# A change to a kernel

A Trainium2 kernel in raw Bass. Each change is traced through the code before it is run; then its result is given, and at the end why.

## The inputs

The reference program's inputs, by name, type and shape:

~~~text
x: float32 [2, 512, 512]
ctx_768: float32 [2, 8192, 384]
L0_xattn_Wq: float32 [512, 512]
L0_xattn_bq: float32 [512]
L0_xattn_Wk: float32 [384, 512]
L0_xattn_bk: float32 [512]
L0_xattn_Wv: float32 [384, 512]
L0_xattn_bv: float32 [512]
L0_xattn_W1: float32 [512, 1024]
L0_xattn_b1: float32 [1024]
L0_xattn_W2: float32 [1024, 512]
L0_xattn_b2: float32 [512]
L0_attn_ln1_g: float32 [512]
L0_attn_ln1_b: float32 [512]
L0_attn_ln2_g: float32 [512]
L0_attn_ln2_b: float32 [512]
L0_attn_rms_w: float32 [512]
L0_attn_in_proj_w: float32 [512, 1024]
L0_attn_conv_w: float32 [512, 4]
L0_attn_conv_b: float32 [512]
L0_attn_x_proj_w: float32 [512, 96]
L0_attn_dt_proj_w: float32 [64, 512]
L0_attn_dt_proj_b: float32 [512]
L0_attn_A_log: float32 [512, 16]
L0_attn_D_param: float32 [512]
L0_attn_out_proj_w: float32 [512, 512]
L0_attn_ffn_w1: float32 [512, 2048]
L0_attn_ffn_b1: float32 [2048]
L0_attn_ffn_w2: float32 [2048, 512]
L0_attn_ffn_b2: float32 [512]
L0_ffn_W_fc: float32 [2048, 512]
L0_ffn_b_fc: float32 [2048]
L0_ffn_A_fc: float32 [16, 512]
L0_ffn_B_fc: float32 [2048, 16]
L0_ffn_W_proj: float32 [512, 2048]
L0_ffn_b_proj: float32 [512]
L0_ffn_A_proj: float32 [16, 2048]
L0_ffn_B_proj: float32 [512, 16]
~~~

## The kernel

This version passes the check below. Parts that the changes do not touch are left out, as marked.

~~~python
from contextlib import ExitStack
import numpy as np
import concourse.bass as bass
from concourse import mybir
P = 128
F32 = mybir.dt.float32
F32R = mybir.dt.float32r
ALU = mybir.AluOpType
ACT = mybir.ActivationFunctionType
AX = mybir.AxisListType
NB = 2
NTOK = 512
NT = NTOK // P
D = 512
KD = D // P
SEQ = 8192
CD = 384
KC = CD // P
NH = 16
HD = D // NH
HG = P // HD
NG = NH // HG
CH = 1024
NCH = SEQ // CH
MT = CH // P
BLK = CH // 512
SCALE = 1.0 / float(np.sqrt(HD))
HE = HD + 1
SROWS = 3 * HD + 2
F1 = 2 * D
F2 = 4 * D
# ... lines 32 to 43 left out
NGB = NCH * NG
NGT = NB * NGB
UPG = HG * MT
UNITS = NGT * UPG
A_UNITS = NT * BLK
A_AHEAD = UPG + 9
WORK_BANKS = 2
S_BANK = 2
S_BANKS = 3
DEN_BANK = 5
O_BANK = 6
SIDE_BANK = 7
# ... lines 56 to 61 stand in the diff
SIDE_STEPS = SIDE_SPAN - 1
SIDE_EARLY = 13
TERMS = 3 * KC
VM = 2
PIECES = {"K": TERMS, "V": VM * TERMS}
PIECES_AT = {kind: [range(r * n // SIDE_STEPS, (r + 1) * n // SIDE_STEPS) for r in range(SIDE_STEPS)]
             for kind, n in PIECES.items()}
KS = 3
HIGH_AT = {34: 0, 58: 1}
LOW_AT = {2: (0, 0), 3: (1, 2)}
P_SLOTS = 4
BURST = 2
BURSTS = NGT * MT // BURST
NSUM = 4
RUNS = NGT * MT // NSUM
CHUNK_RUNS = NG * MT // NSUM
ADDS = NSUM - 1
STEPS = (NGT - 1) * UPG + T_LAG + 2
ATTENDED = UNITS - UPG + T_LAG - UPG + 2
TURNED = UNITS + BURST * HG + 2
def lead_in():
    side = [(kind, g, i) for kind, g in (("K", 0), ("K", 1), ("V", 0), ("V", 1)) for i in range(2)] + [("K", 2, 0)]
    a = [("A", n) for n in range(A_AHEAD + SB_AHEAD)]
    first = HG * A_UNITS + 4
    work = a[:first] + [("M", 0)] + a[first:]
    order = [(x, range(PIECES[x[0]])) for x in side[:2]]
    pieces = [(x, n) for x in side[4:7] for n in range(PIECES["V"])]
    share = -(-len(pieces) // (first - 2 - 2 * TERMS))
    for n, x in enumerate(work):
        order.append((x, None))
        if n % 2 == 0 and n // 2 < KD * KD:
            order.append((("Q", n // 2 // KD), range(n // 2 % KD, n // 2 % KD + 1)))
        if n < 2 * TERMS:
            order.append((side[2 + n // TERMS], range(n % TERMS, n % TERMS + 1)))
        elif n < first - 2:
            here = pieces[(n - 2 * TERMS) * share:(n - 2 * TERMS + 1) * share]
            for x in side[4:7]:
                mine = [m for y, m in here if y == x]
                if mine:
                    order.append((x, range(mine[0], mine[-1] + 1)))
        elif n < first - 2 + TERMS:
            r = n - first + 2
            order.append((side[7], range(r * VM, (r + 1) * VM)))
            order.append((side[8], range(r, r + 1)))
    return side, work, order
def work_at(i):
    u, items = i + SB_AHEAD, []
    if u + A_AHEAD < NGT * HG * A_UNITS:
# ... lines 110 to 117 stand in the diff
    g, n = divmod(n, len(SIDE_UNITS))
    if g + SIDE_AHEAD < NGT and r < SIDE_STEPS:
        return (SIDE_UNITS[n][0], g + SIDE_AHEAD, SIDE_UNITS[n][1]), PIECES_AT[SIDE_UNITS[n][0]][r]
    return None
def last_piece(x, pieces):
    return x[0] != "Q" and pieces[-1] == PIECES[x[0]] - 1
def high_at(i):
    u = i + SB_AHEAD
    c, half = u // (NG * UPG) + 1, HIGH_AT.get(u % (NG * UPG))
    return [(c, half, f) for f in range(KC)] if half is not None and c < NB * NCH else []
def low_at(run, n):
    c = run // CHUNK_RUNS + 1
    half, at = LOW_AT.get(run % CHUNK_RUNS, (None, None))
    return (c, half) if at == n and c < NB * NCH else None
# ... lines 132 to 134 left out
for _x in LEAD_WORK + [x for i in range(STEPS) for x in work_at(i)]:
    WORK_POS[_x] = len(WORK_POS)
for _x in LEAD_SIDE + [(k, g, i) for g in range(SIDE_AHEAD, NGT) for k, i in SIDE_UNITS]:
# ... lines 138 to 140 left out
assert WORK_N % WORK_BANKS == 0
# ... lines 142 to 151 left out
FREED = {x: sum(y[0] == x[0] for y in list(SIDE_POS)[:n + 1]) for x, n in SIDE_POS.items()}
# ... lines 153 to 156 left out
PAIRS = NB * S_ALL
# ... lines 158 to 212 left out
def emit(nc, t_in, out):
    with ExitStack() as ctx:
        def sem(name):
            return ctx.enter_context(nc.semaphore(name))
        def sb(name, shape, dt=F32, c=ctx):
            return c.enter_context(nc.sbuf_tensor(name, shape, dt))
        q_rows = nc.dram_tensor("q_rows", (2, P, KD, NTOK), F32, kind="Internal").ap()
        wk_rows = nc.dram_tensor("wk_rows", (NG, P, 2, KC, P), F32, kind="Internal").ap()
        o_rows = nc.dram_tensor("o_rows", (NB, P, NH * NT, HE), F32, kind="Internal").ap()
        bc_rows = nc.dram_tensor("bc_rows", (NB, 2, NS * NTOK), F32, kind="Internal").ap()
# ... lines 223 to 246 left out
        s_var = [sem(f"s_var{b}") for b in range(NB)]
        s_std = [sem(f"s_std{b}") for b in range(NB)]
        s_ready = [sem(f"s_ready{i}") for i in range(8)]
        s_free = [sem(f"s_free{i}") for i in range(8)]
        s_norm = [sem(f"s_norm{b}") for b in range(NB)]
        s_qsplit = sem("s_qsplit")
        s_qs = [sem(f"s_qs{g}") for g in range(NG)]
        s_qsave = sem("s_qsave")
        s_qload = sem("s_qload")
        s_osave = sem("s_osave")
# ... lines 257 to 262 stand in the diff
        s_wfree = sem("s_wfree")
        s_side = sem("s_side")
        s_kfree = sem("s_kfree")
        s_vfree = sem("s_vfree")
        s_kvh = sem("s_kvh")
        s_ks = [sem(f"s_ks{g}") for g in range(NG)]
        s_fin = sem("s_fin")
# ... lines 270 to 275 left out
        s_alpha = sem("s_alpha")
        s_resc = sem("s_resc")
        s_ot = sem("s_ot")
        s_dt = sem("s_dt")
        s_xr = [sem(f"s_xr{b}") for b in range(NB)]
# ... lines 281 to 284 left out
        s_den = sem("s_den")
# ... lines 286 to 299 left out
        s_dA = sem("s_dA")
        s_bx = sem("s_bx")
        s_scan = sem("s_scan")
        s_hc = sem("s_hc")
        s_ysum = sem("s_ysum")
        s_y = sem("s_y")
        s_fin_out = sem("s_fin_out")
# ... lines 307 to 313 stand in the diff
        std = [sb(f"std{b}", [P, NT]) for b in range(NB)]
        msq = [sb(f"msq{b}", [P, NT]) for b in range(NB)]
        negA = sb("negA", [P, KD, NS])
        qstat = sb("qstat", [P, 2, 4])
        qmax = sb("qmax", [P, Q_PARTS])
        warm = sb("warm", [P, 1])
        COL = {}
# ... lines 321 to 327 left out
        def bank(w):
            return ps[:, UNIT_BANK[w], :]
        att = ExitStack()
        qs = sb("qs", [P, NH, NTOK], F32R, att)
        Wkg = sb("Wkg", [P, 2, KC, P], F32R, att)
        Wvh = sb("Wvh", [P, KC, D], F32R, att)
        with ExitStack() as c:
            Wv = sb("Wv", [P, KC, D], c=c)
        Wvl = sb("Wvl", [P, KC, D], F32R, att)
        Oacc = sb("Oacc", [P, NH * NT, HE], c=att)
        m_run = sb("m_run", [P, NH * NT], c=att)
        with ExitStack() as c:
            sb("first_keys", [P, (KS - 1) * HG, CH], F32R, c)
            Wkh = sb("Wkh", [P, KC, D], F32R, c)
            with ExitStack() as lo:
                Wk = sb("Wk", [P, KC, D], c=lo)
            Wkl = sb("Wkl", [P, KC, D], F32R, c)
        ks = sb("ks", [P, KS * HG, CH], F32R, att)
        KH = sb("KH", [P, CH], F32R, att)
        KL = sb("KL", [P, CH], F32R, att)
        cTh = sb("cTh", [P, KC, CH], F32R, att)
        with ExitStack() as c:
            cT = sb("cT", [P, KC, CH], c=c)
        cTl = sb("cTl", [P, KC, CH], F32R, att)
        V = sb("V", [P, 2, MT, 2 * HG * HD], c=att)
        qscope = ExitStack()
        Wq = sb("Wq", [P, KD, D], c=qscope)
        xin = sb("xin", [P, NT, D], c=qscope)
        xq = sb("xq", [P, NT, D], c=qscope)
        xqT = sb("xqT", [P, KD, NTOK], c=qscope)
        QH = sb("QH", [P, KD, NTOK], F32R, qscope)
        QL = sb("QL", [P, KD, NTOK], F32R, qscope)
        qscope.close()
        pf = sb("pf", [P, P_SLOTS, HG * NTOK], c=att)
        psum = sb("psum", [P, 2, HG * NTOK], c=att)
        ot = sb("ot", [P, NTOK], c=att)
        dt_ = sb("dt_", [P, NTOK], c=att)
        pm = sb("pm", [P, HG * NT, BLK + 1], c=att)
# ... lines 366 to 372 stand in the diff
        def place(name, at, shape, dt=F32):
            with ExitStack() as c:
                if at:
                    sb("below_" + name, [P, at], mybir.dt.uint8, c)
                return sb(name, shape, dt, c)
        def pair(name, at, shape, dt=F32):
            return [place(f"{name}{b}", at + 8 * K * b, shape, dt) for b in range(NB)]
        x_res = pair("x_res", 0, [P, NT, D])
        tn = pair("tn", 16 * K, [P, NT, D])
# ... lines 382 to 384 left out
        hr = pair("hr", 32 * K, [P, NT, D])
        delta = pair("delta", 32 * K, [P, KD, NTOK])
        tTh = pair("tTh", 32 * K, [P, KD, NTOK], F32R)
        xa = pair("xa", 48 * K, [P, NT, D])
# ... lines 389 to 394 left out
        oin = [place(f"oin{b}", 112 * K + b * (8 * K + 256), [P, NH * NT, HE]) for b in range(NB)]
# ... lines 396 to 398 left out
        w_in = place("w_in", 144 * K, [P, KD, 2 * D])
        w_x = place("w_x", 160 * K, [P, KD, RK + 2 * NS])
        rden = place("rden", 129 * K, [P, NH * NT])
        bv = place("bv", 130 * K, [P, D])
        w_dt = place("w_dt", 162 * K, [RK, D])
        dbc = place("dbc", 164 * K, [RK + 2 * NS, NTOK])
        m1b = place("m1b", 166 * K, [P, 4, D])
        xip = place("xip", 176 * K - 256, [P, KD, NTOK + TAPS])
        xw2 = place("xw2", 184 * K, [P, F1 // P, D])
# ... lines 408 to 410 left out
        w_out = place("w_out", 192 * K, [P, KD, D])
        m3b = place("m3b", 200 * K, [P, 2, D])
        row = place("row", 204 * K, [P, D])
# ... lines 414 to 418 left out
        lBp = place("lBp", 136 * K, [LRS, D])
# ... lines 420 to 425 left out
        lBp_s = place("lBp_s", 198 * K, [LRS, D], F32R)
# ... lines 427 to 432 left out
        def proj_weights(f):
            return qB[f // (F2 // P // 2)][:, f % (F2 // P // 2) * D:(f % (F2 // P // 2) + 1) * D]
# ... lines 435 to 452 left out
        def piece_used(eng, n):
            b, p = divmod(n, PER_BATCH)
            if p < PIECES_1:
                unit_ready(eng, (b, "ffn1", PIECE * p + PIECE - 1))
            elif p < PER_BATCH - 1:
# ... lines 458 to 460 left out
        def work_count(x):
            return WORK_POS[x] + 1
        def work_bank(x):
            return ps[:, WORK_POS[x] % WORK_BANKS, :]
# ... lines 465 to 470 left out
        def keys_of(g, j):
            return g % KS * HG + j
# ... lines 473 to 476 left out
        def _(sp):
# ... lines 478 to 482 left out
            def load_context(c, i):
                half = slice(i * CH // 2, (i + 1) * CH // 2)
                b, at = divmod(c * CH + i * (CH // 2), SEQ)
# ... lines 486 to 493 left out
            sp.wait_ge(s_norm[0], NT)
            load_x(1)
            def next_queries(g):
                sp.wait_ge(s_sb, UPG * (NGB - NG + g + 1))
                for j in range(HG):
                    hi, lo = (q_rows[a, j * HD:(j + 1) * HD, g, :] for a in range(2))
                    for r, src in enumerate((hi, hi, lo)):
                        sp.dma_start(qs[r * HD:(r + 1) * HD, g * HG + j, :].bitcast(F32), src
# ... lines 502 to 508 stand in the diff
                for j in range(HG):
                    hi = KH[j * HD:(j + 1) * HD, :].bitcast(F32)
                    lo = KL[j * HD:(j + 1) * HD, :].bitcast(F32)
                    for r, src in enumerate((hi, lo, hi)):
                        sp.dma_start(ks[r * HD:(r + 1) * HD, keys_of(g, j), :].bitcast(F32), src
                                     ).then_inc(s_ks[g % NG], 16)
            def max_rows(g):
                sp.wait_ge(s_wfree, work_count(("M", g)) + WORK_BANKS)
                for r, src in enumerate((Th, Tl)):
                    sp.dma_start(qs[3 * HD + r:3 * HD + r + 1, g % NG * HG:(g % NG + 1) * HG, :]
# ... lines 519 to 521 left out
            for g in range(NG):
                unit_emptied(sp, (0, "q", g))
                for j in range(HG // 2 if g < 2 else HG):
                    hi = QH[j * HD:(j + 1) * HD, g, :].bitcast(F32)
                    lo = QL[j * HD:(j + 1) * HD, g, :].bitcast(F32)
                    for r, src in enumerate((hi, hi, lo)):
                        sp.dma_start(qs[r * HD:(r + 1) * HD, g * HG + j, :].bitcast(F32), src
# ... lines 529 to 541 left out
            def load_out(b):
                sp.dma_start(oin[b][:], o_rows[b]).then_inc(s_oload[b], 16)
# ... lines 544 to 546 left out
            def first_of_rest():
                sp.wait_ge(s_side, side_count(("V", NGT - 1, 1)))
                sp.dma_start(bv[:].unsqueeze(1), t_in["m1b"][:, 4:5, :]).then_inc(s_w["bv"], 16)
                load_out(0)
                keys_stacked(sp, NGT - 1)
                sp.wait_ge(s_sb, UPG * (NGT - 1))
                for i in range(2):
                    sp.dma_start(xw1[:, i, :, :], t_in["W1"][:, i * F1 // 2:(i + 1) * F1 // 2]
                                 .rearrange("(k p) n -> p k n", p=P)).then_inc(s_w["w1"], 16)
                load_residual(0)
            for g in range(NGT):
# ... lines 558 to 572 stand in the diff
                    sp.wait_ge(s_side, side_count(("K", g + 3, 0)))
                    load_context(g // NG + 1, 0)
                if g % NG == 1 and more:
                    sp.wait_ge(s_side, side_count(("V", g + 2, 1)))
                    load_context(g // NG + 1, 1)
                if g + 1 < NGT:
                    max_rows(g + 1)
                if g == NGT - 2:
                    first_of_rest()
            for g in range(NG):
                save_out(1, g)
            sp.wait_ge(s_osave, 2 * NG * 16)
            load_out(1)
            arrive(sp)
            all_arrived(sp)
            sp.dma_start(xw2[:], t_in["W2"].rearrange("(k p) n -> p k n", p=P)).then_inc(s_w["w2"], 16)
            sp.dma_start(m1b[:], t_in["m1b"][:, 0:4, :]).then_inc(s_w["m1b"], 16)
            sp.dma_start(w_in[:], t_in["in_proj"].rearrange("(k p) n -> p k n", p=P)).then_inc(s_w["in"], 16)
            sp.dma_start(w_x[:], t_in["x_proj"].rearrange("(k p) n -> p k n", p=P)).then_inc(s_w["m2s"], 16)
            sp.dma_start(w_dt[:], t_in["dt_proj"]).then_inc(s_w["m2s"], 16)
            load_residual(1)
            sp.dma_start(m3b[:], t_in["m3b"][:, 0:2, :]).then_inc(s_w["m3b"], 16)
            sp.dma_start(row[:].unsqueeze(1), t_in["m3b"][:, 2:3, :]).then_inc(s_w["row"], 16)
# ... lines 596 to 608 left out
            def load_piece(n):
                b, p = divmod(n, PER_BATCH)
# ... lines 611 to 635 left out
            def load_integers(i, dst, parts):
# ... lines 637 to 640 left out
                for at, part in enumerate(parts):
# ... lines 642 to 660 left out
            sp.dma_start(row[:].unsqueeze(1), t_in["m3b"][:, 3:4, :]).then_inc(s_w["row"], 16)
            for b in range(NB):
                for t in range(NT):
                    sp.wait_ge(s_fin_out, b * NT + t + 1)
                    sp.dma_start(out[b, t * P:(t + 1) * P, :], x_res[b][:, t, :]).then_inc(s_out, 16)
            sp.wait_ge(s_out, NB * NT * 16)
        @block.gpsimd
        def _(pool):
            pool.memset(ident[:], 0.0).then_inc(s_ident, 1)
# ... lines 670 to 692 stand in the diff
                pool.wait_ge(s_chi[i], (c + 1) * KC)
                pool.tensor_tensor(cTl[:, :, part], cT[:, :, part], cTh[:, :, part].bitcast(F32),
                                   ALU.subtract).then_inc(s_clo[i], KC)
            def keep_max(of):
                g = of % NG
                r = slice(g * HG * NT, (g + 1) * HG * NT)
                pool.wait_ge(s_fin, of + 1)
                if of > 0:
                    pool.wait_ge(s_alpha, of)
                pool.tensor_tensor(dm[:], m_run[:, r], mn[:], ALU.subtract).then_inc(s_dm, 1)
                pool.wait_ge(s_dm, of + 1)
                if of // NG == NCH - 1:
# ... lines 705 to 707 left out
                if of + 1 < NGT:
                    if of // NG == NCH - 1 and g == NG - 1:
                        pool.memset(pm[:, :, BLK], LOWEST).then_inc(s_seed, 1)
                    else:
                        n = (of + 1) % NG
                        pool.tensor_copy(pm[:, :, BLK], m_run[:, n * HG * NT:(n + 1) * HG * NT]).then_inc(s_seed, 1)
            pool.wait_ge(s_lowest, 1)
            keep_max(0)
# ... lines 716 to 722 stand in the diff
                    pool.wait_ge(s_den, run - 1)
                for n in range(ADDS):
                    tile = NSUM * run + n + 1
                    pool.wait_ge(s_exp, HG * (tile + 1))
                    before = pf[:, (tile - 1) % P_SLOTS, :] if n == 0 else acc
                    pool.tensor_tensor(acc, before, pf[:, tile % P_SLOTS, :], ALU.add).then_inc(s_sum, 1)
                    pool.wait_ge(s_sum, run * ADDS + (n + 1))
                    if n == 0 and low_at(run, 2):
                        low_context(*low_at(run, 2))
                if run % (MT // NSUM) == 0 and run // (MT // NSUM) + 1 < NGT:
                    keep_max(run // (MT // NSUM) + 1)
            arrive(pool)
            all_arrived(pool)
            for i in range(2):
                pool.wait_ge(s_absmax, i + 1)
                pool.partition_all_reduce(qstat[:, i, 1:2], qstat[:, i, 0:1], P,
                                          bass.bass_isa.ReduceOp.max).then_inc(s_allmax, 1)
        @block.vector
        def _(dve):
            dve.memset(cols[:, COL["eps"][0]:COL["eps"][0] + 1], EPS).then_inc(s_eps, 1)
            for i in range(8):
                dve.memset(stats[0][:, 0, 0:1], 0.0).then_inc(s_free[i], 1)
                dve.wait_ge(s_free[i], 1)
            dve.memset(stats[0][:, 0, 0:1], 0.0).then_inc(s_wfree, WORK_BANKS)
            dve.wait_ge(s_wfree, WORK_BANKS)
# ... lines 748 to 755 left out
            roots = [0] * NB
            def spread_of(b, t, src, rms=False):
# ... lines 758 to 761 left out
                if rms:
                    link(dve.tensor_tensor(var, mean, mean, ALU.mult))
                    dve.tensor_tensor(var, variance, var, ALU.add).then_inc(s_var[b], 1)
                else:
                    dve.tensor_scalar(var, variance, 0.0, None, ALU.add).then_inc(s_var[b], 1)
                roots[b] += 1
                return roots[b]
            def normalise(b, t, n, src, dst, gain=None, shift=None, rms=False, signal=None):
# ... lines 770 to 775 left out
                else:
                    last = dve.tensor_scalar(dst[:, t, :], src[:, t, :], mean, root, ALU.subtract,
                                             ALU.mult)
                    if gain is not None:
                        link(last)
                        link(dve.tensor_tensor(dst[:, t, :], dst[:, t, :], gain, ALU.mult))
                        last = dve.tensor_tensor(dst[:, t, :], dst[:, t, :], shift, ALU.add)
# ... lines 783 to 805 left out
            def queries(b, g):
# ... lines 807 to 810 left out
                dve.tensor_scalar(QH[:, g, :], bank(w), col("bq", g), None, ALU.add
                                  ).then_inc(s_qsplit, 1)
                dve.wait_ge(s_qsplit, b * NG + (g + 1))
                dve.scalar_tensor_tensor(QL[:, g, :], bank(w), col("bq", g), QH[:, g, :].bitcast(F32),
                                         ALU.add, ALU.subtract).then_inc(s_free[UNIT_BANK[w]], 1)
            def low_context(c, i, f):
                part = slice(i * CH // 2, (i + 1) * CH // 2)
# ... lines 818 to 830 left out
            def low_keys(x):
                dve.wait_ge(s_kvh, FREED[x])
                part = slice(x[2] * 512, (x[2] + 1) * 512)
                dve.scalar_tensor_tensor(KL[:, part], ps[:, side_bank(x), :], col("bk", x[1] % NG),
                                         KH[:, part].bitcast(F32), ALU.add, ALU.subtract
# ... lines 836 to 841 left out
            def empty(x):
                dve.wait_ge(s_work, work_count(x))
                src = work_bank(x)
                if x[0] == "A":
                    of, n = divmod(x[1], HG * A_UNITS)
                    dve.tensor_reduce(pm[:, n // BLK, n % BLK:n % BLK + 1], src, AX.X, ALU.max
                                      ).then_inc(s_wfree, 1)
                    if n == HG * A_UNITS - 1:
                        new_max(x, of)
                elif x[0] == "M":
                    rows = src[0:HG * NT, 0:P]
                    dve.tensor_copy(Th[:], rows).then_inc(s_mhalf, 1)
# ... lines 854 to 869 stand in the diff
                if of > 0:
                    dve.wait_ge(s_seed, of)
                dve.tensor_reduce(mn[:], pm[:], AX.X, ALU.max).then_inc(s_fin, 1)
                dve.wait_ge(s_fin, of + 1)
                dve.tensor_scalar(nm[:], mn[:], -1.0, None, ALU.mult).then_inc(s_nm, 1)
            def attended(b):
                dve.wait_ge(s_oload[b], 16)
                link(dve.reciprocal(rden[:].unsqueeze(2), oin[b][:, :, HD:HE]))
                if b == 0:
                    dve.wait_ge(s_w["bv"], 16)
                for t in range(NT):
                    o = oin[b][:].rearrange("p (h t) e -> p h t e", t=NT)[:, :, t, 0:HD]
                    r = rden[:].rearrange("p (h t) -> p h t", t=NT)[:, :, t:t + 1]
                    link(dve.tensor_tensor(tn[b][:, t, :].rearrange("p (h d) -> p h d", h=NH), o,
                                           r.broadcast_to([P, NH, HD]), ALU.mult))
                    dve.tensor_tensor(tn[b][:, t, :], tn[b][:, t, :], bv[:], ALU.add).then_inc(s_norm[b], 1)
            for nth, (x, pieces) in enumerate(LEAD_IN):
# ... lines 887 to 893 left out
                elif x[0] == "Q":
                    if pieces[-1] == KD - 1:
                        queries(1, x[1])
                elif x[0] == "K" and x[1] > 0 and last_piece(x, pieces):
                    low_keys(x)
            for i in range(STEPS):
                if i == ATTENDED:
                    dve.wait_ge(s_sb, UPG * (NGT - 1))
                    attended(0)
                if i == TURNED:
                    dve.wait_ge(s_side, side_count(("V", NGT - 1, 1)))
# ... lines 905 to 919 left out
            def scaled_normal(b, t, n):
# ... lines 921 to 924 left out
                link(dve.tensor_tensor(hr[b][:, t, :], hr[b][:, t, :], m1b[:, 2, :], ALU.add))
            def half_norm(b, h):
                k, second = divmod(h, 2)
                if not second:
                    if k < NT:
                        w = (b, "xw2", k)
                        unit_ready(dve, w)
                        empties(dve.tensor_tensor(x_res[b][:, k, :], x_res[b][:, k, :], bank(w), ALU.add), w)
# ... lines 933 to 943 left out
            def with_bias(b):
                dve.wait_ge(s_xr[b], 16)
                for t in range(NT):
                    last = dve.tensor_tensor(x_res[b][:, t, :], x_res[b][:, t, :], m1b[:, 0, :], ALU.add)
                link(last)
            def add_norm(b):
                for t in range(NT):
                    last = dve.tensor_tensor(xa[b][:, t, :], xa[b][:, t, :], hr[b][:, t, :], ALU.add)
                last.then_inc(s_hr, 1)
                dve.wait_ge(s_hr, b + 1)
            def conv(b, f):
# ... lines 955 to 957 left out
                link(dve.tensor_scalar(xc[b][:, f, :], xip[:, f, 1:1 + NTOK], col("conv_w", f * TAPS),
                                       col("conv_b", f), ALU.mult, ALU.add))
                for j in range(1, TAPS):
                    last = dve.scalar_tensor_tensor(xc[b][:, f, :], xip[:, f, 1 + j:1 + j + NTOK],
                                                    col("conv_w", f * TAPS + j), xc[b][:, f, :],
                                                    ALU.mult, ALU.add)
# ... lines 964 to 970 left out
            def positive_part(e):
                w = (0, "dt", e)
                dve.wait_ge(s_abs, e + 1)
                empties(dve.tensor_scalar(above[:, e, :], bank(w), col("dt_b", e), 0.0, ALU.add, ALU.max), w)
            def step_sizes_0(e):
# ... lines 976 to 979 left out
                link(dve.tensor_tensor(delta[0][:, e, :], above[:, e, :], dx[0][:, e, :], ALU.add))
                dve.tensor_tensor(dx[0][:, e, :], delta[0][:, e, :], xc[0][:, e, :], ALU.mult
                                  ).then_inc(s_delta, 1)
            def step_sizes(b, e):
# ... lines 984 to 987 left out
                empties(dve.tensor_scalar(delta[b][:, e, :], bank(w), col("dt_b", e), 0.0, ALU.add, ALU.max), w)
                link(dve.tensor_tensor(delta[b][:, e, :], delta[b][:, e, :], dx[b][:, e, :], ALU.add))
# ... lines 990 to 993 left out
            def gate(b, e):
# ... lines 995 to 998 left out
                empties(dve.scalar_tensor_tensor(xc[b][:, e, :], xc[b][:, e, :], col("Dp", e), bank(w),
                                                 ALU.mult, ALU.add), w)
                dve.tensor_tensor(zs[b][:, e, :], zs[b][:, e, :], xc[b][:, e, :], ALU.mult).then_inc(s_y, 1)
            def mixed(b, t):
                w = (b, "mix_out", t)
                unit_ready(dve, w)
                empties(dve.tensor_tensor(xa[b][:, t, :], xa[b][:, t, :], bank(w), ALU.add), w)
# ... lines 1006 to 1010 left out
            def inputs(j):
                b, i = divmod(j, S_ALL)
                q, e = divmod(i, KD)
# ... lines 1014 to 1020 left out
                dve.tensor_tensor(bx[:, j % S_SLOTS, :, :], BC[:, n % 2, 0, :, :],
                                  dx[b][:, e, :].unsqueeze(1).broadcast_to([P, S_STEP, NTOK]),
# ... lines 1023 to 1065 left out
            for j in range(PAIRS):
# ... lines 1067 to 1070 left out
                for s in range(S_STEP):
                    last = dve.tensor_tensor_scan(bx[:, slot, s, :], dA[:, slot, s, :], bx[:, slot, s, :], 0.0,
                                                  ALU.mult, ALU.add)
# ... lines 1074 to 1080 left out
            def stack_lora(src, dst):
                for r in (0, 2):
                    g = slice(r * LR2, (r + 1) * LR2)
                    link(dve.tensor_copy(dst[g, :], src[g, :]))
                g = slice(LR2, 2 * LR2)
# ... lines 1086 to 1102 left out
            def integers(i, srcs, dsts):
# ... lines 1104 to 1107 left out
                for src in srcs:
                    last = dve.tensor_scalar(src[:], src[:], inv, MAGIC, ALU.mult, ALU.add)
# ... lines 1110 to 1116 left out
            def lora_rows(b, stage, i):
# ... lines 1118 to 1122 left out
                g = slice(2 * LR2, LRS)
                empties(dve.scalar_tensor_tensor(ranks[g, :], src[g, :], twice[g, :], ranks[g, :].bitcast(F32), ALU.mult,
                                                 ALU.subtract), w)
            def fed(b):
                for t in range(NT):
# ... lines 1128 to 1131 left out
                    empties(dve.tensor_tensor(xa[b][:, t, :], xa[b][:, t, :], bank(w), ALU.add), w)
                for t in range(NT):
                    last = dve.tensor_tensor(xa[b][:, t, :], xa[b][:, t, :], row[:], ALU.add)
                if b == NB - 1:
# ... lines 1136 to 1139 left out
            def third_norm(b):
                for t in range(NT + 1):
                    if t < NT:
                        link(dve.tensor_tensor(x_res[b][:, t, :], x_res[b][:, t, :], xa[b][:, t, :], ALU.add))
# ... lines 1144 to 1159 left out
            def finished(b, t):
                w = (b, "proj", t)
                unit_ready(dve, w)
                ins = dve.scalar_tensor_tensor(x_res[b][:, t, :], bank(w), qstat[:, 1, 2:3], x_res[b][:, t, :],
                                               ALU.mult, ALU.add)
                ins.then_inc(s_free[UNIT_BANK[w]], 1)
                unit_emptied(dve, w)
                dve.tensor_tensor(x_res[b][:, t, :], x_res[b][:, t, :], row[:], ALU.add).then_inc(s_fin_out, 1)
# ... lines 1168 to 1207 left out
        def _(act):
            act.wait_ge(s_small, 32)
            act.activation(negA[:], negA[:], ACT.Exp).then_inc(s_negA, 1)
# ... lines 1211 to 1213 left out
            roots = [0] * NB
# ... lines 1215 to 1220 left out
            def high_context(c, i, f):
                part = slice(i * CH // 2, (i + 1) * CH // 2)
                act.wait_ge(s_ctx[i], 16 * (c + 1))
                act.copy(cTh[:, f, part], cT[:, f, part]).then_inc(s_chi[i], 1)
            for t in range(NT):
                root(0, t)
            act.wait_ge(s_wk, 16)
            act.copy(Wkh[:], Wk[:]).then_inc(s_whi, 1)
            for i in range(2):
                for f in range(KC):
# ... lines 1231 to 1239 stand in the diff
                if x[0] == "K":
                    if x[1] > 0:
                        keys_stacked(act, x[1] - 1)
                    act.activation(KH[:, x[2] * 512:(x[2] + 1) * 512], src, ACT.Identity,
                                   bias=col("bk", x[1] % NG)).then_inc(s_kvh, 1)
                else:
                    pair, q = x[1] // 2, x[1] % 2 * 2 + x[2]
                    if q == 0 and pair >= 2:
                        act.wait_ge(s_pv, MT * (2 * pair - 2))
                    act.copy(V[:, pair % 2, q * VM:(q + 1) * VM, :].rearrange("p m d -> p (m d)"), src
                             ).then_inc(s_vfree, 1)
            def probabilities(u):
                act.wait_ge(s_sb, (u + 1))
                tile, j = divmod(u, HG)
                if j == 0 and tile >= P_SLOTS:
                    old = tile - P_SLOTS
                    act.wait_ge(s_pv, (old + 1))
                    act.wait_ge(s_sum, old // NSUM * ADDS + max(old % NSUM, 1))
                act.activation(pf[:, tile % P_SLOTS, j * NTOK:(j + 1) * NTOK], ps[:, S_BANK + u % S_BANKS, :],
                               ACT.Exp, scale=SCALE).then_inc(s_exp, 1)
# ... lines 1260 to 1267 stand in the diff
            for t in range(NT):
                root(1, t)
            act.wait_ge(s_wv, 16)
            act.copy(Wvh[:], Wv[:]).then_inc(s_whi, 1)
            for g in range(2):
                unit_emptied(act, (0, "q", g))
                for j in range(HG // 2, HG):
                    hi = QH[j * HD:(j + 1) * HD, g, :].bitcast(F32)
                    lo = QL[j * HD:(j + 1) * HD, g, :].bitcast(F32)
                    for r, src in enumerate((hi, hi, lo)):
                        act.dma_start(qs[r * HD:(r + 1) * HD, g * HG + j, :].bitcast(F32), src
# ... lines 1279 to 1286 left out
            for i in range(STEPS):
                side = side_ends(i - 1)
                if side and side[0] == "K":
                    take_side(side)
                if i + SB_AHEAD < UNITS:
                    probabilities(i + SB_AHEAD)
                if side and side[0] == "V":
                    take_side(side)
                for part in high_at(i):
# ... lines 1296 to 1303 stand in the diff
            arrive(act)
            def hidden(b, fs):
                for f in fs:
                    w = (b, "xw1", f)
                    unit_ready(act, w)
                    act.activation(xhid[:, f, :], bank(w), ACT.Relu, bias=col("b1", f)).then_inc(s_free[UNIT_BANK[w]], 1)
            def turned(b, stage, dst):
# ... lines 1311 to 1315 left out
            def diagonals(f):
                if f == 0:
                    unit_ready(act, (1, "xw2", NT - 1))
                for j in range(f * TAPS, (f + 1) * TAPS):
                    last = act.activation(diag[:, j, :], ident[:], ACT.Identity, scale=col("conv_w", j))
# ... lines 1321 to 1335 left out
            def half_roots(b, h):
                k, second = divmod(h, 2)
# ... lines 1338 to 1348 left out
            def decays(b):
                if b == 0:
                    act.activation(warm[:], col("eps"), ACT.Exp)
# ... lines 1352 to 1355 left out
                for e in range(KD):
                    act.wait_ge(s_abs, b * (2 * KD) + (e + 1))
                    act.activation(dx[b][:, e, :], dx[b][:, e, :], ACT.Exp, scale=-1.0).then_inc(s_abs, 1)
# ... lines 1359 to 1366 left out
            def gelu(b, f):
                w = (b, "fc", f)
                unit_ready(act, w)
                act.activation(hid(f), bank(w), ACT.Gelu, bias=col("b_fc", f), scale=qstat[:, 0, 2:3]
                               ).then_inc(s_free[UNIT_BANK[w]], 1)
            def beside(j):
# ... lines 1373 to 1378 left out
                if j == TURN_1 + 1:
                    act.wait_ge(s_hr, NB)
# ... lines 1381 to 1412 left out
            for j in range(PAIRS):
                b, i = divmod(j, S_ALL)
                q, e = divmod(i, KD)
# ... lines 1416 to 1419 left out
                for s in range(S_STEP):
                    n = S_STEP * q + s
                    last = act.activation(dA[:, j % S_SLOTS, s, :], delta[b][:, e, :], ACT.Exp,
                                          scale=negA[:, e, n:n + 1])
# ... lines 1424 to 1444 left out
        def _(pe):
# ... lines 1446 to 1465 left out
            def fill_side(x, pieces):
                dst = ps[:, side_bank(x), :]
# ... lines 1468 to 1475 left out
                for n in pieces:
                    m, n = divmod(n, TERMS)
                    f, term = divmod(n, 3)
                    if x[0] == "K":
# ... lines 1480 to 1483 left out
                        half = slice(i * CH // 2, (i + 1) * CH // 2)
                        last = pe.matmul(dst, w[term == 2], (cTh, cTl)[term == 1][:, f, half], start=(n == 0),
                                         stop=(n == TERMS - 1))
                    else:
# ... lines 1488 to 1490 left out
                        pair = slice(g // 2 * 2 * P, (g // 2 + 1) * 2 * P)
# ... lines 1492 to 1496 left out
            def fill(x):
                pe.wait_ge(s_wfree, work_count(x))
                dst = work_bank(x)
                if x[0] == "A":
                    of, n = divmod(x[1], HG * A_UNITS)
                    j, (t, i) = n // A_UNITS, divmod(n % A_UNITS, BLK)
                    h = of % NG * HG + j
                    if n == 0:
                        keys_stacked(pe, of)
                        pe.wait_ge(s_qs[of % NG], (of // NGB + 1) * (48 * HG))
                    last = pe.matmul(dst, qs[0:3 * HD, h, t * P:(t + 1) * P],
                                     ks[0:3 * HD, keys_of(of, j), i * 512:(i + 1) * 512], start=True, stop=True)
                elif x[0] == "M":
                    pe.wait_ge(s_nm, x[1] + 1)
                    last = pe.transpose(dst[0:HG * NT, 0:P], nm[:], ident[:])
                elif x[0] == "T":
# ... lines 1513 to 1515 left out
                else:
                    pe.wait_ge(s_dt, x[1] + 1)
# ... lines 1518 to 1520 left out
            def scores(u):
                g, n = divmod(u, UPG)
                m, j = divmod(n, HG)
# ... lines 1524 to 1528 left out
                if u == UPG * (KS - 1):
                    pe.wait_ge(s_ones2, 16)
                pe.matmul(ps[:, S_BANK + u % S_BANKS, :], ks[0:SROWS, keys_of(g, j), m * P:(m + 1) * P],
                          qs[0:SROWS, h, :], start=True, stop=True).then_inc(s_sb, 1)
            def values(tile):
                g, m = divmod(tile, MT)
# ... lines 1535 to 1537 left out
                    side_freed(pe, LEAD_SIDE[-1])
                pe.wait_ge(s_exp, HG * (tile + 1))
                for j in range(HG):
                    at = (g % 2 * HG + j) * HD
                    last = pe.matmul(ps[j * HD:(j + 1) * HD, O_BANK, :], V[:, g // 2 % 2, m, at:at + HD],
                                     pf[:, tile % P_SLOTS, j * NTOK:(j + 1) * NTOK],
                                     start=(m == 0), stop=(m == MT - 1))
# ... lines 1545 to 1562 stand in the diff
            def burst(n):
                if n < BURSTS:
                    for tile in range(BURST * n, BURST * (n + 1)):
                        values(tile)
                run, rest = divmod(BURST * n, NSUM)
                if n > 0 and rest == 0 and run < RUNS:
                    sums(run - 1)
# ... lines 1570 to 1579 left out
            for nth, (x, pieces) in enumerate(LEAD_IN):
# ... lines 1581 to 1587 left out
                if x == LEAD_WORK[0]:
                    turned(1, "ln_q_T")
                if pieces is None:
                    fill(x)
                elif x[0] == "Q":
                    query_piece((1, "q", x[1]), pieces[0])
                else:
# ... lines 1595 to 1601 stand in the diff
            for i in range(STEPS):
                if i == TURNED:
                    side_freed(pe, ("V", NGT - 1, 1))
                    pe.wait_ge(s_exp, UNITS)
                    turn(0, "att_T", tn[0], NT)
                if i + SB_AHEAD < UNITS:
                    for x in work_at(i):
# ... lines 1609 to 1614 left out
                if i > 0 and i % (BURST * HG) == 0 and i // (BURST * HG) - 1 <= BURSTS:
                    burst(i // (BURST * HG) - 1)
                for x in work_at(i):
                    if x[0] == "D":
# ... lines 1619 to 1688 left out
            def y_sum(j):
                b, i = divmod(j, S_ALL)
                q, e = divmod(i, KD)
# ... lines 1692 to 1799 left out
def kernel(**inputs):
    import numpy as _np
    import concourse.bacc as _bacc
# ... lines 1803 to 1806 left out
    def columns(v):
        return v.reshape(-1, P).T
    def spread(*vs):
        return _np.ascontiguousarray(_np.broadcast_to(_np.stack(vs), (P, len(vs), vs[0].shape[0])))
    conv_w = arr("L0_attn_conv_w").reshape(KD, P, TAPS).transpose(1, 0, 2).reshape(P, KD * TAPS)
    data = {
# ... lines 1813 to 1821 left out
                      arr("L0_attn_rms_w"), arr("L0_xattn_bv")),
        "m3b": spread(arr("L0_attn_ln2_g"), arr("L0_attn_ln2_b"), arr("L0_attn_ffn_b2"), arr("L0_ffn_b_proj")),
        "A_log": arr("L0_attn_A_log"),
        "in_proj": arr("L0_attn_in_proj_w"), "x_proj": arr("L0_attn_x_proj_w"),
        "dt_proj": arr("L0_attn_dt_proj_w"), "out_proj": arr("L0_attn_out_proj_w"),
        "ffn_w1": arr("L0_attn_ffn_w1"), "ffn_w2": arr("L0_attn_ffn_w2"),
        "W_fcT": arr("L0_ffn_W_fc").T, "W_projT": arr("L0_ffn_W_proj").T,
# ... lines 1829 to 1835 stand in the diff
        arrays[f"in_{name}"] = a
        t_in[name] = nc.dram_tensor(f"in_{name}", a.shape, _mybir.dt.from_np(a.dtype), kind="ExternalInput").ap()
    out = nc.dram_tensor("out_0", (NB, NTOK, D), F32, kind="ExternalOutput").ap()
    emit(nc, t_in, out)
    r = _run(nc, [arrays], core_ids=[0])
    return r.results[0]["out_0"]
~~~

## The check

Each version is built for the chip and then run in the instruction-level simulator with its race detector on. The run must end, and the outputs must be finite and agree with the reference within bounds. A version can fail by a data race, a semaphore race, a deadlock, NaN or inf, wrong values, a read of memory that it has not written, or a refusal by the build. The simulator fills memory that was never written with NaN and refuses most reads of bytes that still belong to an earlier tile.

## Change 1, to the kernel above

~~~diff
--- before.py
+++ after.py
@@ -56,6 +56,7 @@
 SB_AHEAD = 2
 M_STEP = UPG - 6
 T_LAG = UPG + 15
+D_LAG = 1
 SIDE_UNITS = [("K", 0), ("V", 0), ("K", 1), ("V", 1)]
 SIDE_AHEAD = 2
 SIDE_SPAN = UPG // len(SIDE_UNITS)
@@ -110,8 +111,11 @@
         items.append(("A", u + A_AHEAD))
     if u % UPG == M_STEP and u // UPG + 1 < NGT:
         items.append(("M", u // UPG + 1))
-    if i >= T_LAG and (i - T_LAG) % UPG < 2 and (i - T_LAG) // UPG < NGT:
-        items.append((("T", "D")[(i - T_LAG) % UPG], (i - T_LAG) // UPG))
+    g, r = divmod(i - T_LAG, UPG)
+    if 0 <= g < NGT and r == 0:
+        items.append(("T", g))
+    if 0 <= g < NGT and r == D_LAG and g % NG == NG - 1:
+        items.append(("D", g // NG))
     return items
 def side_at(i):
     n, r = divmod(i + SB_AHEAD + SIDE_EARLY, SIDE_SPAN)
@@ -257,6 +261,7 @@
         s_oload = [sem(f"s_oload{b}") for b in range(NB)]
         s_reset = sem("s_reset")
         s_ones = sem("s_ones")
+        s_sel = sem("s_sel")
         s_zero = sem("s_zero")
         s_ctx = [sem(f"s_ctx{i}") for i in range(2)]
         s_work = sem("s_work")
@@ -307,7 +312,7 @@
         s_out = sem("s_out")
         ps = ctx.enter_context(nc.psum_tensor("ps", [P, 8, 512], F32))
         ident = sb("ident", [P, P])
-        ones = sb("ones", [P, HD])
+        sel = sb("sel", [P, NG, HD])
         cols = sb("cols", [P, 96])
         stats = [sb(f"stats{b}", [P, NT, 6]) for b in range(NB)]
         mv = [sb(f"mv{b}", [P, NT, 2]) for b in range(NB)]
@@ -366,7 +371,7 @@
         mn = sb("mn", [P, HG * NT], c=att)
         dm = sb("dm", [P, HG * NT], c=att)
         nm = sb("nm", [P, HG * NT], c=att)
-        al = sb("al", [P, HG * NT], c=att)
+        al = sb("al", [P, 2, HG * NT], c=att)
         Th = sb("Th", [HG * NT, P], F32R, att)
         Tl = sb("Tl", [HG * NT, P], F32R, att)
         att.close()
@@ -502,7 +507,7 @@
                                      ).then_inc(s_qs[g], 16)
             def save_out(b, g):
                 r = slice(g * HG * NT, (g + 1) * HG * NT)
-                sp.wait_ge(s_wfree, work_count(("D", b * NGB + NGB - NG + g)) + WORK_BANKS)
+                sp.wait_ge(s_wfree, work_count(("D", b * NCH + NCH - 1)) + WORK_BANKS)
                 sp.dma_start(o_rows[b, :, r, :], Oacc[:, r, :]).then_inc(s_osave, 16)
             def stack_keys(g):
                 side_freed(sp, ("K", g, 1))
@@ -558,15 +563,16 @@
                 more = g // NG + 1 < NB * NCH
                 if NGB - NG < g <= NGB:
                     next_queries(g - NGB + NG - 1)
-                if NGB - NG + 2 <= g < NGB + 2:
-                    save_out(0, g - NGB + NG - 2)
                 if g + SIDE_AHEAD + 1 < NGT:
                     sp.wait_ge(s_side, side_count(("K", g + SIDE_AHEAD, 1)))
                     sp.dma_start(Wkg[:].bitcast(F32), wk_rows[(g + SIDE_AHEAD + 1) % NG]).then_inc(s_wkg, 16)
                 if g + SIDE_AHEAD < NGT:
                     stack_keys(g + SIDE_AHEAD)
+                if g == NGB:
+                    for n in range(NG):
+                        save_out(0, n)
                 if g == 0:
-                    sp.wait_ge(s_ones, KS)
+                    sp.wait_ge(s_ones, KS - 1)
                     sp.dma_start(ks[3 * HD:SROWS, (KS - 1) * HG:KS * HG, :].bitcast(F32),
                                  ks[3 * HD:SROWS, 0:HG, :].bitcast(F32)).then_inc(s_ones2, 16)
                 if g % NG == 0 and more:
@@ -670,23 +676,25 @@
             pool.wait_ge(s_ident, 1)
             pool.affine_select(out=ident[:], in_=ident[:], compare_op=ALU.not_equal, fill=1.0, base=0,
                                pattern=[[-1, P]], channel_multiplier=1).then_inc(s_ident, 1)
-            pool.memset(ones[:], 1.0).then_inc(s_ones, 1)
-            pool.wait_ge(s_ones, 1)
+            pool.memset(sel[:], 0.0).then_inc(s_sel, 1)
+            pool.wait_ge(s_sel, 1)
+            for g in range(NG):
+                pool.memset(sel[:, g, g:g + 1], 1.0).then_inc(s_sel, 1)
             pool.wait_ge(s_norm[0], NT)
             pool.memset(Oacc[:], 0.0).then_inc(s_zero, 1)
             pool.wait_ge(s_zero, 1)
             for g in range(KS - 1):
                 pool.memset(ks[3 * HD:SROWS, g * HG:(g + 1) * HG, :].bitcast(F32), 1.0).then_inc(s_ones, 1)
-                pool.wait_ge(s_ones, g + 2)
+                pool.wait_ge(s_ones, g + 1)
             def rescale(of):
                 pool.wait_ge(s_alpha, of + 1)
                 if of >= NG:
-                    pool.wait_ge(s_wfree, work_count(("D", of - NG)) + WORK_BANKS)
+                    pool.wait_ge(s_wfree, work_count(("D", of // NG - 1)) + WORK_BANKS)
                 if of // NG == NCH:
                     pool.wait_ge(s_osave, (of % NG + 1) * 16)
                 r = slice(of % NG * HG * NT, (of % NG + 1) * HG * NT)
                 pool.tensor_tensor(Oacc[:, r, :], Oacc[:, r, :],
-                                   al[:].unsqueeze(2).broadcast_to([P, HG * NT, HE]),
+                                   al[:, of % 2, :].unsqueeze(2).broadcast_to([P, HG * NT, HE]),
                                    ALU.mult).then_inc(s_resc, 1)
             def low_context(c, i):
                 part = slice(i * CH // 2, (i + 1) * CH // 2)
@@ -716,7 +724,7 @@
             for run in range(RUNS - 1):
                 if low_at(run, 0):
                     low_context(*low_at(run, 0))
-                if run * NSUM % MT == 0:
+                if run * NSUM % MT == MT - NSUM:
                     rescale(run * NSUM // MT)
                 acc = psum[:, run % 2, :]
                 if run >= 2:
@@ -854,16 +862,15 @@
                     dve.wait_ge(s_mhalf, x[1] + 1)
                     dve.tensor_tensor(Tl[:], rows, Th[:].bitcast(F32), ALU.subtract
                                       ).then_inc(s_wfree, 1)
+                elif x[0] == "T":
+                    g = x[1] % NG
+                    dve.wait_ge(s_resc, x[1] + 1)
+                    o = Oacc[:, g * HG * NT:(g + 1) * HG * NT, 0:HD].rearrange("p (j t) e -> p j t e", j=HG)
+                    parts = src.rearrange("p (t j d) -> p j t d", t=NT, j=HG)
+                    dve.tensor_tensor(o, o, parts, ALU.add).then_inc(s_wfree, 1)
                 else:
-                    g = x[1] % NG
-                    o = Oacc[:, g * HG * NT:(g + 1) * HG * NT, :].rearrange("p (j t) e -> p j t e", j=HG)
-                    if x[0] == "T":
-                        dve.wait_ge(s_resc, x[1] + 1)
-                        o = o[:, :, :, 0:HD]
-                        parts = src.rearrange("p (t j d) -> p j t d", t=NT, j=HG)
-                    else:
-                        o = o[:, :, :, HD]
-                        parts = src.rearrange("p (t j d) -> p j t d", t=NT, j=HG)[:, :, :, 0]
+                    o = Oacc[:, :, HD].rearrange("p (g j t) -> p g j t", g=NG, j=HG)
+                    parts = src.rearrange("p (t j d) -> p d j t", t=NT, j=HG)[:, 0:NG, :, :]
                     dve.tensor_tensor(o, o, parts, ALU.add).then_inc(s_wfree, 1)
             def new_max(x, of):
                 dve.wait_ge(s_wfree, work_count(x) + WORK_BANKS)
@@ -1231,9 +1238,9 @@
                     high_context(0, i, f)
             def shrink(of):
                 act.wait_ge(s_dm, of + 1)
-                if of > 0:
-                    act.wait_ge(s_resc, of)
-                act.activation(al[:], dm[:], ACT.Exp, scale=SCALE).then_inc(s_alpha, 1)
+                if of > 1:
+                    act.wait_ge(s_resc, of - 1)
+                act.activation(al[:, of % 2, :], dm[:], ACT.Exp, scale=SCALE).then_inc(s_alpha, 1)
             def take_side(x):
                 act.wait_ge(s_side, side_count(x))
                 src = ps[:, side_bank(x), :]
@@ -1260,8 +1267,8 @@
             def take_out(of):
                 act.wait_ge(s_pv, MT * (of + 1))
                 act.copy(ot[:], ps[:, O_BANK, :]).then_inc(s_ot, 1)
-            def take_sums(of):
-                act.wait_ge(s_den, MT // NSUM * (of + 1))
+            def take_sums(c):
+                act.wait_ge(s_den, CHUNK_RUNS * (c + 1))
                 act.copy(dt_[:], ps[:, DEN_BANK, :]).then_inc(s_dt, 1)
             for x in LEAD_SIDE[:2]:
                 take_side(x)
@@ -1296,8 +1303,8 @@
                     high_context(*part)
                 if i % UPG == 1 and 1 <= i // UPG <= NGT:
                     take_out(i // UPG - 1)
-                if i % UPG == BURST * HG + 1 and 1 <= i // UPG <= NGT:
-                    take_sums(i // UPG - 1)
+                if i % (NG * UPG) == BURST * HG + 1 and i // (NG * UPG) > 0:
+                    take_sums(i // (NG * UPG) - 1)
                 for x in work_at(i):
                     if x[0] == "M":
                         shrink(x[1])
@@ -1545,18 +1552,21 @@
                 last.then_inc(s_pv, 1)
             def sums(run):
                 g, r = divmod(run, MT // NSUM)
-                if r == 0 and g > 0:
-                    pe.wait_ge(s_dt, g)
+                first = run % CHUNK_RUNS == 0
+                if run == 0:
+                    pe.wait_ge(s_sel, NG + 1)
+                if first and run > 0:
+                    pe.wait_ge(s_dt, run // CHUNK_RUNS)
                 pe.wait_ge(s_sum, (run + 1) * ADDS)
                 for j in range(HG):
-                    last = pe.matmul(ps[j * HD:(j + 1) * HD, DEN_BANK, :], ones[:],
-                                     psum[:, run % 2, j * NTOK:(j + 1) * NTOK], start=(r == 0),
-                                     stop=(r == MT // NSUM - 1))
+                    last = pe.matmul(ps[j * HD:(j + 1) * HD, DEN_BANK, :], sel[:, g % NG, :],
+                                     psum[:, run % 2, j * NTOK:(j + 1) * NTOK], start=first,
+                                     stop=(run % CHUNK_RUNS == CHUNK_RUNS - 1))
                 last.then_inc(s_den, 1)
             def last_sums():
                 for tile in range(NGT * MT - NSUM, NGT * MT):
                     for j in range(HG):
-                        last = pe.matmul(ps[j * HD:(j + 1) * HD, DEN_BANK, :], ones[:],
+                        last = pe.matmul(ps[j * HD:(j + 1) * HD, DEN_BANK, :], sel[:, NG - 1, :],
                                          pf[:, tile % P_SLOTS, j * NTOK:(j + 1) * NTOK], start=False,
                                          stop=(tile == NGT * MT - 1))
                 last.then_inc(s_den, 1)
@@ -1595,7 +1605,7 @@
                     fill_side(x, pieces)
             for g in range(KD):
                 unit_emptied(pe, (1, "q", g))
-            pe.wait_ge(s_ones, KS)
+            pe.wait_ge(s_ones, KS - 1)
             for u in range(SB_AHEAD):
                 scores(u)
             fill_side(*LEAD_PIECES)
@@ -1829,7 +1839,7 @@
         "A_fcT": arr("L0_ffn_A_fc").T, "B_fcT": _np.tile(arr("L0_ffn_B_fc").T, (6, 1)),
         "A_projT": arr("L0_ffn_A_proj").T, "B_projT": _np.tile(arr("L0_ffn_B_proj").T, (6, 1)),
     }
-    nc = _bacc.Bacc("TRN2", target_bir_lowering=False, num_devices=1)
+    nc = _bacc.Bacc("TRN2", target_bir_lowering=False, num_devices=1, dynamic_dma_scratch_size=2048)
     arrays, t_in = {}, {}
     for name, a in data.items():
         a = _np.ascontiguousarray(a)
~~~

### Trace

**Step 1. Hunks in order.**
1. `D_LAG = 1` is new.
2. `work_at`: T stays one per group. D becomes one per chunk, `("D", g // NG)`.
3. `s_sel` is added.
4. `ones` [P,32] becomes `sel` [P,4,32].
5. `al` gets two slots.
6. `save_out` waits for D of chunk `b * NCH + NCH - 1`.
7. SP loop: the four saves of batch 0 move to `g == NGB`, and `s_ones` is awaited to KS-1.
8. Pool setup fills `sel`. `rescale` waits for the chunk's D and reads `al[:, of % 2, :]`.
9. Pool run loop: `rescale` is called at `run * NSUM % MT == MT - NSUM`.
10. DVE `empty`: D adds every group's denominators into `Oacc[:, :, HD]`.
11. ACT `shrink` writes a slot of `al` and waits for `s_resc` at of-1.
12. ACT `take_sums(c)` runs per chunk.
13. Its call moves to `i % 128 == 9`.
14. PE `sums` and `last_sums` use `sel` in bank 5, with one start per chunk.
15. PE waits for `s_ones` at KS-1.
16. The builder gets a 2048-byte DMA scratch.

**Step 2. Constants.** NT=4, HG=4, NG=4, MT=8, NCH=8, NGB=32, NGT=64, UPG=32, UNITS=2048. RUNS = 64·8/4 = 128, CHUNK_RUNS = 8, BURSTS = 256, T_LAG = 47, STEPS = 63·32+49 = 2065.

**Step 3. Work list.** T(0) is at i=47, D(0) at 47+96+1 = 144, and D(7) at 1040. T(63) is at 2063 and D(15) at 2064, both inside STEPS. Work items are 2048 A + 64 M + 64 T + 16 D = 2192, which is even, so `assert WORK_N % WORK_BANKS == 0` holds.

**Step 4. `sel`.** `memset(sel, 0.0)` raises `s_sel` to 1 and Pool waits for it. Four disjoint column memsets then raise it to 5. PE waits for `NG + 1` = 5 before run 0, so every writer has finished before the first read. The operand `sel[:, g % NG, :]` is [128,32], as `ones` was.

Removing the `ones` increment lowers `s_ones` by one. The Pool waits g+1 and both waits on KS-1 = 2 match the two remaining memsets.

**Step 5. Does one start per chunk keep four sums apart?** `sel[:, g, :]` has ones only in column g, so row j·32+g receives group g's sum and the other rows receive zero. Run 0 starts in each of the four quadrants; runs 1 to 7 add. The Trainium skill's PSUM page says that `first_mm` clears its bank over the quadrants written, so the four j starts do not harm one another. Run 8 starts afresh after `s_dt` reaches 1. `last_sums` covers run 127, which is no start, and uses column 3, since 63 % 4 = 3. The arithmetic is right.

**Step 6. `take_sums` order.** `sums(7)` is emitted at run 8, so n=16 and i=136. ACT takes it at i=137 after `s_den` ≥ 8, and D(0) at 144 waits for `s_dt` ≥ 1. The last call is at i=2057 with c=15 and needs 128 increments: 127 from `sums` and one from `last_sums`. The line that calls `last_sums` is left out.

**Step 7. D's shapes.** `Oacc[:, :, HD]` is [P,64], split into (g j t) = [P,4,4,4]. `parts` is p d j t cut to d 0..3, also [P,4,4,4]. The one PSUM input and three free dims match what T already uses. T and D touch different columns on the same queue. T(3) waits for `s_resc` ≥ 4 before D(0), so groups 0 to 3 have been rescaled by then.

**Step 8. `al` slots.** `shrink(of)` writes slot of % 2, which `rescale(of-2)` last read. That rescale brings `s_resc` to of-1, the value awaited. `rescale(of)` waits for `s_alpha` ≥ of+1. Both directions are ordered.

**Step 9. Does the moved `rescale` still run for each group?** The loop is `for run in range(RUNS - 1)`, so run goes 0..126. The old condition `run * NSUM % MT == 0` held at runs 0, 2, ..., 126. That gave 64 calls, of = 0..63.

The new condition is 4·run % 8 == 4, which holds at odd runs. Run 1 gives of = 4//8 = 0, run 3 gives 1, run 63 gives 31, and run 125 gives 500//8 = 62. Group 63 needs run 127, outside the range. That makes 63 calls.

Is there another call for 63? After the loop body, which ends in `keep_max(...)`, the printed lines go straight to `arrive(pool)` and `all_arrived(pool)`. The only `s_resc` increment printed is the one in `rescale`, so `s_resc` ends at 63.

**Step 10. Who needs the 64th?** DVE's T branch has `dve.wait_ge(s_resc, x[1] + 1)`. For T(63), at i=2063, it needs 64, which never comes. DVE stops there. D(15) sits behind it on the same queue, so SP's `save_out(1, g)`, which waits for D(15)'s count plus the bank offset, stops as well. `load_out(1)` and SP's `arrive` follow those saves, so Pool's `all_arrived` should stay blocked too, though its body is left out. No printed line lets T(63) pass.

**Step 11. Earlier stall at the chunk turn?** `rescale(4)` at run 9 waits for D(0). D(0) needs `sums(7)` and so Pool run 7, which is earlier in Pool's program. `sums(8)` needs run 8, also earlier. `T(4)` at i=175 comes after D(0). No cycle there.

At g=32 SP waits for D(7), emitted at 1040. M(33) is emitted at i=1048 and `max_rows(33)` follows the saves, so that order also proceeds.

**Step 12. The saves.** Four DMAs now go out back to back on `s_osave`, and `rescale(32)` waits for 16. The Trainium skill's DMA page warns that DMAs sharing a semaphore can fill each other's count, so the wait could pass before group 0's read of `Oacc` has ended. In the old order saves 0 to 2 could be issued at i≈944 to 1008, after D(28) to D(30), before `rescale(32)` waited. The exposure is thus a narrowing of spacing, not a new kind of wait. It remains a possible race.

**Step 13. Space.** `sel` adds 384 bytes and `al` 64 per partition, both small. How the builder uses the smaller scratch is not printed.

**Step 14. Weighing.** The missing `rescale(63)` stops DVE on every schedule. The shared `s_osave` is only a possible fault. The forecast is a hang at T(63), with `s_resc` at 63 against 64.

Verdict before the run: it deadlocks (chance of passing: 3 in 100).

### Result

The version failed with a semaphore race.

~~~text
SemaphoreRace: Pool (I-2531) waits for semaphore $162 s_osave >= 16, which can be met by SP (I-826) (incremented it to 16) and also by SP (I-832) (incremented it to 64): on hardware the wait may pass after either.
~~~

## Trying a fix

Step 12 found it: Pool's I-2531 is `rescale(32)`, waiting for `s_osave` 16; SP's I-826 and I-832 are the first and fourth saves, reaching 16 and 64. Every such wait must count all four. Steps 9 and 10's missing `rescale(63)` is mended too, after the Pool loop.

~~~diff
--- before.py
+++ after.py
@@ -692,5 +692,5 @@
                     pool.wait_ge(s_wfree, work_count(("D", of // NG - 1)) + WORK_BANKS)
                 if of // NG == NCH:
-                    pool.wait_ge(s_osave, (of % NG + 1) * 16)
+                    pool.wait_ge(s_osave, NG * 16)
                 r = slice(of % NG * HG * NT, (of % NG + 1) * HG * NT)
                 pool.tensor_tensor(Oacc[:, r, :], Oacc[:, r, :],
@@ -740,4 +740,5 @@
                 if run % (MT // NSUM) == 0 and run // (MT // NSUM) + 1 < NGT:
                     keep_max(run // (MT // NSUM) + 1)
+            rescale(NGT - 1)
             arrive(pool)
             all_arrived(pool)
~~~

A wait for 64 counts all four batch 0 saves. Batch 1's saves follow D(15), hence T(63) and all four waits. The saves need only D(7), which precedes `rescale(32)`, so no cycle appears. The added call brings `s_resc` to 64; it needs D(14) and `s_alpha` 64, both available without it. Left-out lines on `last_sums` and the memory layout remain the risk, but a pass is likely. Chance of passing: 87 in 100.

The patched version passed the check.

The run confirms both edits together; it did not test the added `rescale(NGT - 1)` alone, and the patched version was not run on a chip. The patch cures the race and gives up any overlap of `rescale(32)` with saves 1 to 3. "The saves need only D(7)" is false: SP's earlier waits, such as `next_queries(3)` at `s_sb` 1024, also precede them. "Every such wait must count all four" is too strong: a semaphore per save would also do.

## Why change 1 failed

The Trainium skill's DMA page decides it: DMAs in flight on one semaphore can fill each other's count. On a chip, `rescale(32)` could change group 0 while its save reads it. Before, the last save followed `max_rows(33)`, likely past `rescale(32)`; why the check accepted saves 1 and 2 is not shown. For the second fault, a wait above the total of all increments never ends.

The trace in hindsight. Step 12 reached the lines and the right rule, then closed them as "a narrowing of spacing, not a new kind of wait". It placed saves 0 to 2 of the old order but never traced save 3. In the old code that save came at g=33, after `max_rows(33)`, and M(33) is at i=1048; the change issues it with the other three.

Step 12's "i≈944 to 1008" is also early: before those saves SP passes `next_queries(1)` to `next_queries(3)`, which wait for `s_sb` at 960, 992 and 1024, so about i=957, 989 and 1021.

Step 14 ranked this as "only a possible fault" below the hang. The check refused the wait, which falls at of=32, long before T(63).

The hang of steps 9 and 10 follows from the printed lines, provided that no left-out line raises `s_resc`. It was never seen in a run, since the race came first and the patched version adds the missing call.

To carry over. When a change gathers several DMAs that share one semaphore into one place, check every wait for a partial total: unless each later DMA is held until that wait has passed, or until the DMAs it counts have finished, its increments can meet it. A fault met mid-run is reported before a hang at the end.
